# A change to a kernel

A Trainium2 kernel in raw Bass. Each change is traced through the code before it is run; then its result is given, and at the end why.

## The kernel

This version passes the check below. Parts that the changes do not touch are left out, as marked.

~~~python
import concourse.bass as bass
from concourse import mybir
from contextlib import ExitStack
def preact_conv_token_attention(
    nc, x, conv_w, conv_b, bn_g, bn_b, bn_m, bn_v, w_qkvT, b_qkv, w_oT, b_o, ln1_g, ln1_b,
    w1T, b1, w2T, b2, ln2_g, ln2_b, pos, const, out,
):
    f32, bf16, fp16, u32 = mybir.dt.float32, mybir.dt.bfloat16, mybir.dt.float16, mybir.dt.uint32
    ALU, ACT, AX = mybir.AluOpType, mybir.ActivationFunctionType, mybir.AxisListType.X
    B, C, H, _ = x.shape
    HW = H * H
    NB = 128 // C
    G = B // NB
    NH, HD = 8, C // 8
    K, HALF = 192, 96
    KS, DIL = 7, 5
    U = 30
    RQ, BLKS, BW = 30, 6, 5 * H
    XI, RT, RING = 4, 7, 40
    IW = RQ * H
    OUT_T, CUT = 11, (3 * H, 2 * H)
# ... lines 22 to 26 left out
    TOPK_STEPS = 25
# ... lines 28 to 33 left out
    with ctx:
        def sb(name, shape, dt=f32):
            return ctx.enter_context(nc.sbuf_tensor(name, shape, dt))
# ... lines 37 to 39 left out
        def raised(name, per=1, step=1):
            s = ctx.enter_context(nc.semaphore(name))
            counted[s.name] = per, step
            return s
        def upto(s, g, k=None):
            per, step = counted[s.name]
            return step * (per * g + (per if k is None else k + 1))
        NCONST = const.shape[1]
        cst = sb("cst", [128, NCONST])
        at = [0]
# ... lines 50 to 58 left out
        iota_k = take(H, K)
        slot_col = take(HALF, 2)
# ... lines 61 to 69 left out
        w_small = sb("w_small", [128, KS, KS])
        wq = sb("wq", [128, 128])
        wk = sb("wk", [128, 128])
        wv = sb("wv", [128, 128])
        wo = sb("wo", [128, 128])
        w1 = sb("w1", [128, 2, 128])
        w2 = sb("w2", [128, 64])
        qk_bias = sb("qk_bias", [128, 2])
# ... lines 78 to 84 stand in the diff
        imp_b = sb("imp_b", [128, 2 * IW], bf16)
        wgt = sb("wgt", [128, 2, 4 * H])
        res = sb("res", [128, RING * H])
        stats = sb("stats", [128, 28, 6])
        mom = sb("mom", [128, G * NB, 6])
        cvr = sb("cvr", [KS * OUT_T, 2, CW])
        y7 = sb("y7", [H, NB, KS, H])
        yy = sb("yy", [H, NB, H])
# ... lines 93 to 99 stand in the diff
        tb = sb("tb", [H, NB])
        gt = sb("gt", [H, NB, H], bf16)
        eq_cg = sb("eq_cg", [H, 2, NB, H], bf16)
        eq, cg = eq_cg[:, 0], eq_cg[:, 1]
        ce = sb("ce", [H, NB, H])
        tot = sb("tot", [H, 8])
        off = sb("off", [H, 16])
        startend = sb("startend", [H, 2 * NB])
        cs = sb("cs", [H, NB, 112], bf16)
        hot_a = eq_cg[:].rearrange("p a b j -> p (a b j)")[:, 0:NB * K].rearrange("p (b k) -> p b k", k=K)
        hot = sb("hot", [H, NB, K], bf16)
        im = ce
        parts = sb("parts", [H, 3, NB, H], bf16)
        col = sb("col", [HALF, 8])
# ... lines 114 to 119 left out
        tok_t = sb("tok_t", [128, K])
        q_t = sb("q_t", [128, K])
        k_b = sb("k_b", [128, NB, K])
        vpad = sb("vpad", [HALF, 2, NB * NH + 3, 8])
        qm = sb("qm", [128, NH, K])
        pr = sb("pr", [128, 2, 6, K])
        least = sb("least", [128, 2, 2])
        pt = sb("pt", [HALF, 2, 2, 6 * 128])
        o_t = sb("o_t", [128, K])
        rden = sb("rden", [HALF, 2, 4])
        o_tok = sb("o_tok", [HALF, 2, NB, C])
        act_t = sb("act_t", [128, K])
        hid = sb("hid", [128, 2, K])
# ... lines 133 to 139 left out
        tr = pb("tr", [128, 512])
# ... lines 141 to 144 left out
        COUNT, OFFS, TOTS, THR = 440, 468, 476, 484
# ... lines 146 to 162 left out
        cv_w = [raised(f"cv_w{i}", NB, 16) for i in range(2)]
        y7_in = [raised(f"y7_in{b}", 1, 32) for b in range(NB)]
        y_ok = raised("y_ok", NB)
        gelu_ok = raised("gelu_ok")
        imp_ok = raised("imp_ok", 2)
        imp_w = raised("imp_w", 1, 16)
        flat_in = raised("flat_in", 1, 16)
# ... lines 170 to 175 stand in the diff
        tot_ok = raised("tot_ok")
        off_ok = raised("off_ok")
        hot_ok = raised("hot_ok")
        pick_ok = raised("pick_ok")
        pick_rd = raised("pick_rd")
        im_ok = raised("im_ok")
        part_ok = raised("part_ok")
# ... lines 183 to 213 left out
        v2_ok = raised("v2_ok")
        t2_ok = raised("t2_ok")
        scat = raised("scat", 1, 8 * 16)
        rt_in = [raised(f"rt_in{i}", 1, 16) for i in range(RT)]
        ib_in = [raised(f"ib_in{i}", 2, 48) for i in range(2)]
        pad_w = raised("pad_w", 1, 64)
        rt_tr = raised("rt_tr", U)
        ib_ok = raised("ib_ok", U)
        wgt_ok = raised("wgt_ok", U)
        res_ok = raised("res_ok", U)
        fin_ok = raised("fin_ok", U)
        out_w = [raised(f"out_w{i}", 1, 64) for i in range(4)]
        own = {e: ctx.enter_context(nc.semaphore(f"own_{e}")) for e in ("dve", "act", "pool")}
        block = ctx.enter_context(nc.Block())
        LOAD, INTO, MOMENTS, NORMAL = -21, -11, -5, (-3, -2, -1)
        TAPS, SUM, GELU, IMP_OUT, FLAT = (10, 17, 25, 31), (15, 23, 28, 33), 34, 36, 38
        SEARCH, IMP_IN = 40, 58
        MASKS, SCANS, RANKS, HOT, PICK, INDEX = 65, 66, 68, 70, 72, 72
        GATHER, GATHERS = 74, (3, 3, 3, 3, 3, 3, 3, 3)
        REST, SPLIT, PARTS_OUT = 75, (83, 84, 85), 88
        EMBED, PROJECT, SCORES = 82, 86, 87
        MIX, NORM, FEED, NORM2 = SCORES + 27, SCORES + 28, SCORES + 31, SCORES + 34
        SCATTER, BACK = SCORES + 36, SCORES + 42
        IMPB = (BACK - 3, BACK + 1, BACK + 9, BACK + 16)
        SLOTS = range(INTO, U * G + BACK + 2)
        TWO_BANKS = next(g for g in range(G + 1) if U * g + BACK > U * (G - 1) + INTO + U - 1)
        def back_bank(g, u):
            return xb if g >= TWO_BANKS and u % 2 else tr
        def at(slot, first, n=1):
            g, k = (slot - first) // U, (slot - first) % U
            return [(g, k)] if k < n and 0 <= g < G else []
        def images(slot, first, n=1):
            return [(g, b, slot - first - U * g - BASE[b]) for g in range(G) for b in range(NB)
                    if 0 <= slot - first - U * g - BASE[b] < n]
        score_at, turn_at, value_at = {}, {}, {}
        for v, at0 in enumerate((0, 5, 10, 17)):
            for d, ks in enumerate(((0,), (1,), (2,), (3,), (4, 5))):
                score_at[at0 + d] = [6 * v + k for k in ks]
                turn_at[at0 + 2 + d] = [6 * v + k for k in ks]
            for d in range(4):
                value_at[at0 + 5 + d] = (2 * v + d // 2, d % 2)
        rounds = [[] for _ in range(U)]
        round_end = {}
        for b in range(NB):
            for r in range(4):
                slot = BASE[b] + 2 * r
                if 2 * r + 1 < TALL[b]:
                    rounds[slot].append((4 * b + r, 0, 2))
                    rounds[slot + 1].append((4 * b + r, 2, 4))
                    round_end[slot + 1] = 4 * b + r
                else:
                    rounds[slot].append((4 * b + r, 0, 2))
                    rounds[slot].append((4 * b + r, 2, 4))
                    round_end[slot] = 4 * b + r
        def spans(u):
            parts = []
            for r in range(4 * u, 4 * u + 4):
                if parts and parts[-1][0] == r // RQ:
                    parts[-1][2] += H
                else:
                    parts.append([r // RQ, H * (r - 4 * u), H])
            return parts
        loads = [0]
        x_rows = x.rearrange("m c (q r) j -> m c q (r j)", r=5)
        out_rows = out.rearrange("m c (q r) j -> m c q (r j)", r=5)
        def bands(image, s, first, last):
            return image[:, 4 * first + s:min(4 * last, H // 5):4, :]
# ... lines 281 to 287 left out
        def _(sp):
# ... lines 289 to 298 left out
            for b in range(NB):
                q = slice(C * b, C * b + C)
                for n, w in enumerate((wq, wk, wv)):
# ... lines 302 to 309 left out
            for n, v in enumerate((b_qkv[2 * C:3 * C], b_o, ln1_g, ln1_b, b2, ln2_g, ln2_b)):
                load(rep[:, n], v.rearrange("(o p c) -> o p c", o=1, p=1).broadcast_to([HALF, NB, C]))
            for n, v in enumerate((conv_b, bn_g, bn_b, bn_m, bn_v)):
# ... lines 313 to 330 left out
            def imp_parts_in(g, b):
                if b == 0:
                    sp.wait_ge(pad_w, upto(pad_w, 0))
                    sp.wait_ge(parts_w, upto(parts_w, g))
                if b >= 2:
                    sp.wait_ge(ib_ok, upto(ib_ok, g, (RQ * (b - 1) - 1) // 4))
                elif g:
                    sp.wait_ge(ib_ok, upto(ib_ok, g - 1, (RQ * (b + 3) - 1) // 4))
                for q in range(3):
                    sp.dma_start(imp_b[4 * q:4 * q + 4, IW * (b % 2):IW * (b % 2) + IW].rearrange("s (k r) -> s k r", r=BW),
                                 parts_dram[g, q, b].rearrange("(k s r) j -> s k (r j)", s=4, r=5)).then_inc(ib_in[b % 2], 16)
            def out_store(g, o):
                n = 12 * g + o
                sp.wait_ge(fin_ok, upto(fin_ok, g, (10 * o + 9) // 4))
                for s in range(4):
                    dst = bands(out_rows[NB * g + o // 3], s, 2 * (o % 3), 2 * (o % 3) + 2)
                    sp.dma_start(dst, res[C * s:C * s + C, 10 * H * (n % 4):10 * H * (n % 4) + dst.shape[1] * BW
                                          ].rearrange("p (q r) -> p q r", r=BW)).then_inc(out_w[n % 4], 16)
            def round_out(g, r):
                b, q = r // 4, r // 2 % 2
                sp.wait_ge(cv_cp, upto(cv_cp, g, r))
                if g:
                    sp.wait_ge(y7_in[b], upto(y7_in[b], g - 1))
                sp.dma_start(conv_rows[2 * b + q, 0:KS * OUT_T * CW].rearrange("(p x) -> p x", x=CW), cvr[:, q, :]
                             ).then_inc(cv_w[q], 16)
# ... lines 356 to 386 left out
            for s in SLOTS:
# ... lines 388 to 393 left out
                for g, n in at(s, BACK - 2, 2):
                    for u in range(4 * n, min(4 * n + 4, RT)):
                        back_in(g, u)
                for g, n in at(s, BACK + 1, U - RT):
# ... lines 398 to 406 left out
                for g, n in at(s, BACK + 2, U):
# ... lines 408 to 422 left out
        def _(pe):
            mm = nc.tensor.matmul
            def unit_in(g, u):
# ... lines 426 to 432 left out
                elif g:
# ... lines 434 to 436 left out
                bank = tr if g == 0 and u % 2 else xb
# ... lines 438 to 441 left out
            def conv_part(g, r, first, last_z):
                b, q, half = r // 4, r // 2 % 2, r % 2
                m = NB * g + b
                if first == 0:
                    if r:
                        pe.wait_ge(cv_cp, upto(cv_cp, g, r - 1))
                    elif g:
                        pe.wait_ge(cv_cp, upto(cv_cp, g - 1))
                for z in range(first, last_z):
                    blk_in = 2 * q + z
                    pe.wait_ge(xn_ok, upto(xn_ok, g, 3 * b + blk_in // 2))
                    at0 = BW * blk_in + CUT[0] * half
                    last = mm(cv[:, 0:CUT[half]], w_conv[:, 4 * q + z],
                              X[:, m % XI, at0:at0 + CUT[half]], start=z == 0, stop=z == 3)
# ... lines 456 to 459 left out
            def count(g, k):
                for value in backed[-1:]:
                    pe.wait_ge(res_ok, value)
                pe.wait_ge(cnt_ok, upto(cnt_ok, g, k))
                mm(tr[:, COUNT + k:COUNT + k + 1], blk[:], cnt[:], start=True, stop=True).then_inc(cnt_sum, 1)
                searched.append(upto(small_rd, g, k))
            def unit_back(g, u):
                n = U * g + u
                bank = back_bank(g, u)
                if bank is tr:
                    for value in backed[-1:]:
                        pe.wait_ge(res_ok, value)
                    for value in searched[-1:]:
                        pe.wait_ge(small_rd, value)
                    backed.append(upto(res_ok, g, u))
                else:
                    pe.wait_ge(xt_cp, upto(xt_cp, G - 1))
                    for value in backed_xb[-1:]:
                        pe.wait_ge(res_ok, value)
                    backed_xb.append(upto(res_ok, g, u))
                pe.wait_ge(rt_in[n % RT], upto(rt_in[n % RT], n // RT))
                for r in range(4):
                    last = nc.tensor.transpose(bank[:, H * r:H * r + H], rt[0:H, n % RT, 128 * r:128 * r + 128], ident[0:H, 0:H])
                last.then_inc(rt_tr, 1)
            def spread(g, u):
# ... lines 485 to 489 left out
                elif g:
                    pe.wait_ge(wgt_ok, upto(wgt_ok, g - 1))
                at0 = 4 * H * u % (2 * IW)
                mm(ib[:, 0:4 * H], bones[:], imp_b[:, at0:at0 + 4 * H], start=True, stop=True).then_inc(ib_ok, 1)
            def thresholds(g):
                for value in backed[-1:]:
                    pe.wait_ge(res_ok, value)
                searched.append(upto(small_rd, g, TOPK_STEPS))
                pe.wait_ge(tsel_ok, upto(tsel_ok, g))
                mm(tr[0:H, THR:THR + NB], ones[:, 0:H], tsel[:], start=True, stop=True).then_inc(tb_ok, 1)
            def offsets(g):
                for value in backed[-1:]:
                    pe.wait_ge(res_ok, value)
                searched.append(upto(small_rd, g))
                pe.wait_ge(tot_ok, upto(tot_ok, g))
                mm(tr[0:H, OFFS:OFFS + 8], tri, tot[:], start=True, stop=True)
                mm(tr[0:H, TOTS:TOTS + 8], ones[0:H, 0:H], tot[:], start=True, stop=True).then_inc(off_ok, 1)
# ... lines 507 to 530 left out
            def project(g):
# ... lines 532 to 539 left out
                mm(sc[:, 0, 0:K], wq[:], tok_t[:], start=True, stop=True)
                mm(sc[:, 1, 0:K], wk[:], tok_t[:], start=True, stop=True)
# ... lines 542 to 545 left out
            def scores(g, k):
# ... lines 547 to 549 left out
                if b == 0:
                    pe.wait_ge(qm_ok, upto(qm_ok, g, (256 * m + 255) // (2 * K)))
# ... lines 552 to 555 left out
                for t in range(2):
                    last = mm(sc[:, k % 2, K * t:K * t + K], queries[:, 256 * m + 128 * t:256 * m + 128 * t + 128],
# ... lines 558 to 570 left out
            def values(g, unit):
# ... lines 572 to 578 left out
                for kh in range(2):
                    for q in range(4):
                        h = NH * b + 4 * hh + q
                        last = mm(ms[32 * q:32 * q + 32, 0:K], vpad[:, kh, h:h + 4, :].rearrange("p h d -> p (h d)"),
                                  pt[:, unit % 2, kh, K * q:K * q + K], start=kh == 0, stop=kh == 1, skip_group_check=True)
# ... lines 584 to 613 left out
            def feed_in(g):
# ... lines 615 to 618 left out
                for pair in range(2):
                    last = mm(sc[:, 1, K * pair:K * pair + K], w1[:, pair, :], act_t[:], start=True, stop=True)
# ... lines 621 to 630 left out
            for s in SLOTS:
# ... lines 632 to 640 left out
                for g, n in at(s, BACK, U):
                    unit_back(g, n)
# ... lines 643 to 648 left out
                for g, n in at(s, BACK - 1, U):
# ... lines 650 to 674 left out
                for g, n in at(s, SEARCH, TOPK_STEPS):
                    count(g, n)
# ... lines 677 to 687 left out
        def _(act):
            mine = [0]
            A = nc.scalar.activation
            def link(ins):
                mine[0] += 1
                ins.then_inc(own["act"], 1)
                act.wait_ge(own["act"], mine[0])
            def unit_in(g, u):
# ... lines 696 to 701 left out
                bank = tr if g == 0 and u % 2 else xb
# ... lines 703 to 705 left out
                nc.scalar.copy(stats[0:C, 8:16, :], stats[C:2 * C, 0:8, :])
                nc.scalar.copy(stats[0:C, 16:22, :], stats[2 * C:3 * C, 0:6, :])
                nc.scalar.copy(stats[0:C, 22:28, :], stats[3 * C:4 * C, 0:6, :]).then_inc(stat_cp, 1)
            def round_copy(g, r):
                b, q, half = r // 4, r // 2 % 2, r % 2
                act.wait_ge(conv_ok, upto(conv_ok, g, r))
                if half == 0 and (g or b):
# ... lines 713 to 718 stand in the diff
                       scale=bn[:, 5:6], bias=bn[:, 6:7]))
                A(ge[:], ge[:], ACT.Exp, scale=-1.0).then_inc(gelu_ok, 1)
            def unit_back(g, u):
                n = U * g + u
                act.wait_ge(ib_ok, upto(ib_ok, g, u))
                if n >= 2:
                    act.wait_ge(res_ok, upto(res_ok, 0, n - 2))
                for b, at0, w in spans(u):
                    last = A(wgt[:, n % 2, at0:at0 + w], ib[:, at0:at0 + w], ACT.Identity, scale=mom[:, NB * g + b, 2:3],
                             bias=eps_col[:, 1:2])
                last.then_inc(wgt_ok, 1)
            def embed(g):
                act.wait_ge(tokt_ok, upto(tokt_ok, g))
                nc.scalar.copy(tok_t[:], pp[:, 0:K]).then_inc(tokt_cp, 1)
            def project(g):
# ... lines 734 to 737 left out
                A(q_t[:], sc[:, 0, 0:K], ACT.Identity, scale=-HD ** -0.5, bias=qk_bias[:, 0:1]).then_inc(qk_cp, 1)
                for b in range(NB):
                    rows = slice(C * b, C * b + C)
                    last = A(k_b[rows, b, :], sc[rows, 1, 0:K], ACT.Identity, bias=qk_bias[rows, 1:2])
                last.then_inc(qk_cp, 1)
            def exps(g, k):
# ... lines 744 to 747 left out
                elif m == 0 and g:
                    act.wait_ge(pt_tr, upto(pt_tr, g - 1))
                for t in range(2):
                    last = A(pr[:, unit % 2, 2 * m + t, :], sc[:, k % 2, K * t:K * t + K], ACT.Exp,
                             scale=-1.0, bias=least[:, k % 2, t:t + 1])
                last.then_inc(e_ok, 1)
            def turn(g, k):
# ... lines 755 to 758 left out
                elif m == 0 and g:
# ... lines 760 to 762 left out
            def values(g, unit):
# ... lines 764 to 766 left out
                elif g:
                    act.wait_ge(ot_tr, upto(ot_tr, g - 1))
                nc.scalar.copy(o_t[:], ms[:, 0:K]).then_inc(ot_cp, 1)
            def mix(g):
                act.wait_ge(oa_tr, upto(oa_tr, g))
                nc.scalar.copy(act_t[:], ms[:, 256:256 + K]).then_inc(oa_cp, 1)
            def feed(g):
                act.wait_ge(t1_tr, upto(t1_tr, g))
                nc.scalar.copy(act_t[:], ms[:, 256:256 + K]).then_inc(t1_cp, 1)
            def feed_in(g):
                act.wait_ge(h_ok, upto(h_ok, g))
                A(hid[:].rearrange("p a q -> p (a q)"), sc[:, 1, 0:2 * K], ACT.Relu, bias=b1_col[:]).then_inc(h_cp, 1)
            for m in range(1, XI):
                for s in range(4):
                    load_x(act, m, s)
            quadrants(0, 0)
            for s in SLOTS:
                if s == 24:
                    act.wait_ge(ready, 16 * NL)
                    link(nc.scalar.mul(qk_bias[:, 0:1], qk_bias[:, 0:1], -HD ** -0.5))
                for g, n in at(s, SCORES + 1, U):
                    for k in score_at.get(n, []):
                        exps(g, k)
                for g, n in at(s, INTO, U):
                    unit_in(g, n)
                for g, b, n in images(s, MOMENTS):
                    if g or b:
                        quadrants(g, b)
                for g, n in at(s, SCORES, U):
                    for k in turn_at.get(n, [])[0:1]:
                        turn(g, k)
                for g, n in at(s, BACK - 1, U):
                    unit_back(g, n)
                for g, n in at(s, SCORES, U):
                    for k in turn_at.get(n, [])[1:2]:
                        turn(g, k)
                for g, n in at(s, SCORES, U):
                    if n in value_at and value_at[n][1] == 0:
                        values(g, value_at[n][0])
                for g, n in at(s, 0, U):
                    if n in round_end:
                        round_copy(g, round_end[n])
                for g, n in at(s, MIX):
                    mix(g)
                for g, n in at(s, FEED):
                    feed(g)
                for g, n in at(s, FEED + 1):
                    feed_in(g)
                for g, n in at(s, EMBED + 3):
                    embed(g)
                for g, n in at(s, PROJECT):
# ... lines 818 to 823 stand in the diff
            mine = [0]
            def link(ins):
                mine[0] += 1
                ins.then_inc(own["pool"], 1)
                pool.wait_ge(own["pool"], mine[0])
            def normalise(g, b, part):
                m = NB * g + b
                if part == 0:
                    pool.wait_ge(var_ok, upto(var_ok, g, b))
                    link(gp.tensor_tensor(mom[0:C, m, 2:3], mom[0:C, m, 4:5], eps_col[0:C, 0:1], ALU.pow))
                    for q in range(1, NB):
                        last = gp.tensor_copy(mom[C * q:C * q + C, m, :], mom[0:C, m, :])
# ... lines 836 to 840 left out
                gp.tensor_scalar(v, v, mom[:, m, 3:4], mom[:, m, 2:3], ALU.add, ALU.mult).then_inc(xn_ok, 1)
            def split(g, n):
# ... lines 843 to 846 left out
                if n < 2:
                    link(gp.tensor_copy(parts[:, n], im[:]))
                    link(gp.tensor_tensor(im[:], im[:], parts[:, n], ALU.subtract))
# ... lines 850 to 868 left out
                    if g:
                        pool.wait_ge(s_ok, upto(s_ok, g - 1))
                for h in range(2 * pair, 2 * pair + 2):
                    last = gp.tensor_scalar(qm[:, h, :], q_t[:], head_mask[:, h:h + 1], 1.0, ALU.mult, ALU.mult)
                last.then_inc(qm_ok, 1)
            def finish(g, u):
                pool.wait_ge(res_ok, upto(res_ok, g, u))
                first = 4 * H * ((U * g + u) % (RING // 4))
                for b, at0, w in spans(u):
                    v = res[:, first + at0:first + at0 + w]
                    last = gp.tensor_scalar(v, v, 1.0, mom[:, NB * g + b, 0:1], ALU.mult, ALU.add)
                last.then_inc(fin_ok, 1)
            def norm_last(gain, shift, out_v):
                lo, hi = out_v[:, 0:NB], out_v[:, NB:2 * NB]
                link(gp.tensor_tensor(rs[:, 2, :], rs[:, 1, :], power_in, ALU.pow))
                link(gp.tensor_tensor(out_v[:], out_v[:], rs[:, 2, :].unsqueeze(2).to_broadcast([HALF, 8, C]), ALU.mult))
                gp.tensor_tensor(lo, lo, rep[:, gain], ALU.mult)
                link(gp.tensor_tensor(hi, hi, rep[:, gain], ALU.mult))
                gp.tensor_tensor(lo, lo, rep[:, shift], ALU.add)
                return gp.tensor_tensor(hi, hi, rep[:, shift], ALU.add)
            def scatter(g, part):
                pool.wait_ge(t2_ok, upto(t2_ok, g))
                for k in range(2 * part, 2 * part + 2):
                    gp.indirect_dma_start(table[g], bass.IndirectOffsetOnAxis(ap=idx[:, g % 2, 0, k:k + 1], axis=0),
                                          rb[:, k, :], None).then_inc(scat, 16)
            power_in = eps_col[0:HALF, 0:1].broadcast_to([HALF, 8])
            for s in SLOTS:
                if s == 27:
                    pool.wait_ge(dve_set, upto(dve_set, 0, 2))
                    gp.tensor_tensor(bn[:, 7:8], bn[:, 7:8], eps_col[0:H, 0:1], ALU.pow).then_inc(bn_rstd, 1)
                for g, n in at(s, BACK + 1, U):
                    finish(g, n)
                for k, first in enumerate((PROJECT, PROJECT, PROJECT + 1, PROJECT + 2)):
                    for g, n in at(s, first):
                        masked(g, k)
                for g, n in at(s, NORM + 1):
                    pool.wait_ge(v1_ok, upto(v1_ok, g))
                    norm_last(2, 3, ra).then_inc(t1_ok, 1)
                for g, n in at(s, NORM2 + 1):
                    pool.wait_ge(v2_ok, upto(v2_ok, g))
                    link(norm_last(5, 6, rb))
                    gp.tensor_tensor(rb[:], rb[:], tok_x[:, g % 2], ALU.add).then_inc(t2_ok, 1)
                for g, n in at(s, GATHER, len(GATHERS)):
                    for k in range(sum(GATHERS[:n]), sum(GATHERS[:n + 1])):
                        gather(g, k)
                for g, n in at(s, SCATTER, 4):
# ... lines 915 to 922 left out
        def _(dve):
            v = nc.vector
            mine = [0]
            def post(ins):
                mine[0] += 1
                ins.then_inc(own["dve"], 1)
            def sync():
                dve.wait_ge(own["dve"], mine[0])
            def link(ins):
                post(ins)
                sync()
            CHUNKS = (0, 460, 918, 1376, 1834, 2292, 2750, 3026, 3300)
            def piece(m, n):
# ... lines 936 to 942 left out
                else:
                    post(ins)
            def moments(m):
                dve.wait_ge(stat_cp, upto(stat_cp, m // NB, m % NB))
                link(v.bn_aggr(mom[0:C, m, 0:2], stats[0:C].rearrange("p a b -> p (a b)")))
                post(v.tensor_scalar(mom[0:C, m, 3:4], mom[0:C, m, 0:1], -1.0, None, ALU.mult))
                v.tensor_scalar(mom[0:C, m, 4:5], mom[0:C, m, 1:2], EPS, None, ALU.add).then_inc(var_ok, 1)
            def count(g, k):
# ... lines 951 to 965 stand in the diff
                    link(v.tensor_tensor(th[:, 3:4], th[:, 1:2], th[:, 2:3], ALU.add))
            def find_first(g):
                v.tensor_scalar(tsel[:], first_chunk, th[:, 3:4], None, ALU.mult).then_inc(tsel_ok, 1)
            def find_masks(g):
                dve.wait_ge(tb_ok, upto(tb_ok, g))
                v.tensor_copy(tb[:], tr[0:H, THR:THR + NB]).then_inc(small_rd, 1)
                dve.wait_ge(small_rd, upto(small_rd, g, TOPK_STEPS))
# ... lines 973 to 976 left out
                post(v.tensor_tensor(gt[:], imp[:], level, ALU.is_gt))
                post(v.tensor_tensor(eq, imp[:], level, ALU.is_equal))
            def find_greater(g):
                sync()
                for b in range(NB):
                    post(v.tensor_tensor_scan(cg[:, b], gt[:, b], zrow[:], 0.0, ALU.add, ALU.add))
            def find_equal(g):
                sync()
                for b in range(NB):
                    post(v.tensor_tensor_scan(ce[:, b], eq[:, b], zrow[:], 0.0, ALU.add, ALU.add))
                sync()
                link(v.tensor_copy(tot[:, 0:NB], cg[:, :, H - 1]))
                v.tensor_copy(tot[:, NB:2 * NB], ce[:, :, H - 1]).then_inc(tot_ok, 1)
            def find_ranks(g):
                dve.wait_ge(off_ok, upto(off_ok, g))
                post(v.tensor_copy(off[:, 0:8], tr[0:H, OFFS:OFFS + 8]))
                v.tensor_scalar(off[:, 8:12], tr[0:H, TOTS:TOTS + 4], -1.0, float(K), ALU.mult, ALU.add).then_inc(small_rd, 1)
                dve.wait_ge(small_rd, upto(small_rd, g))
                for b in range(NB):
                    post(v.tensor_scalar(ce[:, b], ce[:, b], off[:, 4 + b:5 + b], off[:, 8 + b:9 + b], ALU.add, ALU.min))
                post(v.tensor_tensor(off[:, 12:16], off[:, 4:8], off[:, 8:12], ALU.min))
            def find_places(g):
                sync()
                for b in range(NB):
                    post(v.scalar_tensor_tensor(cs[:, b, 0:H], cg[:, b], off[:, b:b + 1], ce[:, b], op0=ALU.add, op1=ALU.add))
                post(v.tensor_tensor(startend[:, 0:NB], off[:, 0:4], off[:, 12:16], ALU.add))
                sync()
                post(v.tensor_copy(startend[:, NB:2 * NB], cs[:, :, H - 1]))
            def find_hot(g, half):
# ... lines 1006 to 1009 left out
                for b in two:
                    post(v.tensor_scalar(hot_a[:, b], iota_k, startend[:, b:b + 1], None, ALU.is_ge))
                sync()
                for b in two:
                    ins = v.scalar_tensor_tensor(hot[:, b], iota_k, startend[:, NB + b:NB + b + 1], hot_a[:, b],
                                                 op0=ALU.is_lt, op1=ALU.mult)
                    if b < NB - 1:
                        post(ins)
                    else:
                        ins.then_inc(hot_ok, 1)
            def find_rest(g):
                post(v.tensor_tensor(gt[:, :, 1:H], cs[:, :, 1:H], cs[:, :, 0:H - 1], ALU.subtract))
                post(v.tensor_tensor(gt[:, :, 0], cs[:, :, 0], startend[:, 0:NB], ALU.subtract))
                sync()
                v.scalar_tensor_tensor(im[:].rearrange("p b j -> p (b j)"), gt[:].rearrange("p b j -> p (b j)"), 0.5,
                                       imp[:].rearrange("p b j -> p (b j)"), op0=ALU.is_lt, op1=ALU.mult).then_inc(im_ok, 1)
            def find_index(g, half):
                dve.wait_ge(pick_ok, upto(pick_ok, g))
                ranks = sc[0:HALF, half, 0:448].rearrange("p (b j) -> p b j", j=112)
                below = junk[0:HALF].rearrange("p (b j) -> p b j", j=H)
                sync()
                link(v.tensor_scalar(below, ranks[:, :, 0:H], slot_col[:, half:half + 1], None, ALU.is_le))
                post(v.reduce_sum(col[:, NB * half:NB * half + NB], below, AX))
                sync()
                if half == 0:
                    return
                for half in range(2):
                    ks = slice(NB * half, NB * half + NB)
                    ranks = sc[0:HALF, half, 0:448].rearrange("p (b j) -> p b j", j=112)
                    post(v.scalar_tensor_tensor(pixf[:, 2, ks], ranks[:, :, 110], float(H), col[:, ks], op0=ALU.mult, op1=ALU.add))
                    last = v.scalar_tensor_tensor(pixf[:, 0, ks], col[:, ks], 480.0, ranks[:, :, 111], op0=ALU.mult, op1=ALU.add)
                    if half == 0:
                        post(last)
                last.then_inc(pick_rd, 1)
                dve.wait_ge(pick_rd, upto(pick_rd, g))
                sync()
                post(v.tensor_tensor(pixf[:, 0], pixf[:, 0], tab_base, ALU.add))
                post(v.tensor_tensor(pixf[:, 1], pixf[:, 2], imp_base, ALU.add))
# ... lines 1048 to 1051 left out
            def importance_sum(g, b):
                dve.wait_ge(y7_in[b], upto(y7_in[b], g))
                v.reduce_sum(yy[:, b], y7[:, b].rearrange("p k j -> p j k"), AX).then_inc(y_ok, 1)
            def importance(g, n):
# ... lines 1056 to 1058 left out
                link(v.tensor_scalar(yy[:, b], ge[:, b], 1.0, None, ALU.add))
                v.reciprocal(ge[:, b], yy[:, b]).then_inc(imp_ok, 1)
            def diagonals(g):
                eye = ident[0:C, 0:C].unsqueeze(1).to_broadcast([C, NB, C])
                for half, kind in enumerate((0, 2)):
                    last = v.tensor_tensor(diag[:, 128 * half:128 * half + 128].rearrange("p (b c) -> p b c", c=C), eye,
                                           mom[0:C, NB * g:NB * g + NB, kind].unsqueeze(2).to_broadcast([C, NB, C]), ALU.mult)
                    if half == 0:
                        post(last)
                last.then_inc(diag_ok, 1)
            def embed(g):
# ... lines 1070 to 1074 left out
                for half in range(2):
                    ks = slice(NB * half, NB * half + NB)
                    post(v.tensor_tensor(tok[:, ks], tok_x[:, g % 2, ks], m, ALU.subtract))
                sync()
                for half in range(2):
                    ks = slice(NB * half, NB * half + NB)
                    post(v.tensor_tensor(tok[:, ks], tok[:, ks], r, ALU.mult))
                sync()
                link(v.tensor_tensor(tok[:], tok[:], tok_imp[:].unsqueeze(2).to_broadcast([HALF, 8, C]), ALU.mult))
                v.tensor_tensor(tok[:], tok[:], tok_pos[:], ALU.add).then_inc(tok_ok, 1)
            def value_rows(g):
                dve.wait_ge(qkv_ok, upto(qkv_ok, g))
                for half in range(2):
                    last = v.tensor_tensor(vpad[:, half, 0:NB * NH, 0:HD],
                                           ms[0:HALF, 128 * half:128 * half + 128].rearrange("p (h d) -> p h d", d=HD),
                                           rep[:, 0].rearrange("p b (h d) -> p (b h) d", d=HD), ALU.add)
                    if half == 0:
                        post(last)
                last.then_inc(v_cp, 1)
            def least_of(g, k):
# ... lines 1095 to 1097 left out
                elif g:
                    dve.wait_ge(e_ok, upto(e_ok, g - 1))
                v.tensor_reduce(least[:, k % 2], sc[:, k % 2, 0:2 * K].rearrange("p (h q) -> p h q", q=K),
                                AX, ALU.min).then_inc(least_ok, 1)
            def values(g, unit):
# ... lines 1103 to 1105 left out
                link(v.reciprocal(rden[:], o[:, :, :, HD]))
# ... lines 1107 to 1109 left out
            def norm_first(y, bias, res_in, out_v):
                for half in range(2):
                    post(v.tensor_tensor(out_v[:, halves[half]], y[:, halves[half]], rep[:, bias], ALU.add))
                sync()
                link(v.tensor_tensor(out_v[:], out_v[:], res_in[:], ALU.add))
                link(v.reduce_sum(rs[:, 0, :], out_v[:], AX))
                link(v.tensor_scalar(rs[:, 0, :], rs[:, 0, :], 1.0 / C, None, ALU.mult))
                link(v.tensor_tensor(out_v[:], out_v[:], rs[:, 0, :].unsqueeze(2).to_broadcast([HALF, 8, C]), ALU.subtract))
                link(v.tensor_tensor(sq[:], out_v[:], out_v[:], ALU.mult))
                link(v.reduce_sum(rs[:, 3, :], sq[:], AX))
                return v.tensor_scalar(rs[:, 1, :], rs[:, 3, :], 1.0 / C, EPS, ALU.mult, ALU.add)
            def unit_back(g, u):
                n = U * g + u
                dve.wait_ge(rt_tr, upto(rt_tr, g, u))
                dve.wait_ge(wgt_ok, upto(wgt_ok, g, u))
                if 4 * n >= RING:
                    for o in range((4 * n - RING) // 10, (4 * n + 3 - RING) // 10 + 1):
                        dve.wait_ge(out_w[o % 4], upto(out_w[o % 4], o // 4))
                first = 4 * H * (n % (RING // 4))
                for b, at0, w in spans(u):
                    last = v.scalar_tensor_tensor(res[:, first + at0:first + at0 + w], back_bank(g, u)[:, at0:at0 + w],
                                                  mom[:, NB * g + b, 0:1], wgt[:, n % 2, at0:at0 + w],
                                                  op0=ALU.subtract, op1=ALU.mult)
                    if at0 + w < 4 * H:
                        post(last)
                last.then_inc(res_ok, 1)
            for w in (ms, imp_b, w_conv, wq, wk, wv, wo, w1, w2, y7, vpad, zrow, xt, mom, cvr, rs, k_b):
# ... lines 1137 to 1142 stand in the diff
            for n in range(8):
                piece(0, n)
            moments(0)
            dve.wait_ge(cst_in, upto(cst_in, 0))
            dve.wait_ge(w_in, upto(w_in, 0))
            for z in range(8):
                for s in range(4):
                    low = 4 * (z // 4 * 2 + z % 4) + s - OUT_T * (z // 4) - 3
                    t0, t1 = max(0, low), min(OUT_T - 1, low + KS - 1)
                    if t0 <= t1 and 4 * (z // 4 * 2 + z % 4) + s < 2 * OUT_T:
                        q = slice(C * s, C * s + C)
                        taps = w_conv[q, z, 0:KS * OUT_T].rearrange("p (k t) -> p k t", t=OUT_T)
                        post(v.tensor_copy(taps[:, :, t0:t1 + 1], w_small[q, :, t0 - low:t1 - low + 1]))
            post(v.tensor_copy(blk[:], blk_f))
            for b in range(NB):
                post(v.tensor_copy(cs[:, b, 110:112], row_cols))
            sync()
            v.tensor_copy(bones[:], bones_f).then_inc(dve_set, 1)
            for s in SLOTS:
                if s == 26:
                    dve.wait_ge(ready, 16 * NL)
                    link(v.tensor_scalar(bn[:, 7:8], bn[:, 4:5], EPS, None, ALU.add))
                    v.tensor_tensor(bn[:, 6:7], bn[:, 0:1], bn[:, 3:4], ALU.subtract).then_inc(dve_set, 1)
                if s == 29:
                    dve.wait_ge(bn_rstd, upto(bn_rstd, 0))
# ... lines 1168 to 1177 stand in the diff
                    if n in value_at and value_at[n][1]:
                        values(g, value_at[n][0])
                for g, n in at(s, SCORES, U):
                    for k in score_at.get(n, [])[0:1]:
                        least_of(g, k)
                for g, n in at(s, PROJECT + 1):
                    value_rows(g)
                for g, b, n in images(s, INTO, 6):
                    if g or b:
                        for k in ((0, 1), (2,), (3,), (4,), (5,), (6, 7))[n]:
                            piece(NB * g + b, k)
# ... lines 1189 to 1196 stand in the diff
                    find_ranks(g)
                for b in range(NB):
                    for g, n in at(s, SUM[b]):
                        importance_sum(g, b)
                for g, n in at(s, GELU + 1):
                    importance(g, 0)
                for g, n in at(s, MASKS - 1):
# ... lines 1204 to 1233 left out
def constants(H, C, NB, NH, K):
# ... lines 1235 to 1241 left out
    return np.concatenate([wide(a) for a in (
        np.eye(128), np.ones((128, 128)), rows[:, None] < rows[None, :], p[:, None] // 32 == p[None, :] // 32,
        (p[:, None] % C // (C // NH)) == np.arange(NH)[None, :], np.tile(np.arange(K), (H, 1)),
# ... lines 1245 to 1263 left out
    B, C, H, _ = a["x"].shape
# ... lines 1265 to 1280 left out
~~~

## The check

Each version is built for the chip and then run in the instruction-level simulator with its race detector on. The run must end, and the outputs must be finite and agree with the reference within bounds. A version can fail by a data race, a semaphore race, a deadlock, NaN or inf, wrong values, a read of memory that it has not written, or a refusal by the build. The simulator fills memory that was never written with NaN and refuses most reads of bytes that still belong to an earlier tile.

## Change 1, to the kernel above

~~~diff
--- before.py
+++ after.py
@@ -78,7 +78,7 @@
         b1_col = sb("b1_col", [128, 1])
         rep = sb("rep", [HALF, 7, NB, C])
         bn = sb("bn", [H, 8])
-        eps_col = sb("eps_col", [128, 2])
+        eps_col = sb("eps_col", [128, 3])
         X = sb("X", [128, XI, IW])
         xt = sb("xt", [112, 4, 512])
         rt = sb("rt", [112, RT, 512])
@@ -93,7 +93,7 @@
         ge = sb("ge", [H, NB, H])
         imp = sb("imp", [H, NB, H])
         flat = sb("flat", [128, FL])
-        th = sb("th", [128, 4])
+        th = sb("th", [128, 5])
         cnt = sb("cnt", [128, 1], fp16)
         tsel = sb("tsel", [128, NB])
         junk = sb("junk", [128, 4 * H], bf16)
@@ -170,6 +170,7 @@
         imp_in = raised("imp_in", 1, 16)
         cnt_ok = raised("cnt_ok", TOPK_STEPS)
         cnt_sum = raised("cnt_sum", TOPK_STEPS)
+        th_ok = raised("th_ok", TOPK_STEPS - 2)
         small_rd = raised("small_rd", TOPK_STEPS + 2)
         tsel_ok = raised("tsel_ok")
         tb_ok = raised("tb_ok")
@@ -713,6 +714,11 @@
                     act.wait_ge(cv_w[q], upto(cv_w[q], 0, NB * g + b - 1))
                 rows = cvr[:, q, :].rearrange("p (r j) -> p r j", j=H + 15)[:, 3 * half:5 if half else 3, 15:H + 15]
                 nc.scalar.copy(rows, cv[0:KS * OUT_T, 0:CUT[half]].rearrange("p (r j) -> p r j", j=H)).then_inc(cv_cp, 1)
+            def refine(g, k):
+                act.wait_ge(cnt_sum, upto(cnt_sum, g, k))
+                A(th[:, 4:5], tr[:, COUNT + k:COUNT + k + 1], ACT.Sign, bias=eps_col[:, 2:3]).then_inc(small_rd, 1)
+                act.wait_ge(small_rd, upto(small_rd, g, k))
+                A(th[:, 0:1], th[:, 4:5], ACT.Identity, scale=2.0 ** -(k + 2), bias=th[:, 0:1]).then_inc(th_ok, 1)
             def importance(g):
                 act.wait_ge(y_ok, upto(y_ok, g))
                 link(A(ge[:].rearrange("p b j -> p (b j)"), yy[:].rearrange("p b j -> p (b j)"), ACT.Gelu,
@@ -818,6 +824,8 @@
                     project(g)
                 for g, n in at(s, GELU):
                     importance(g)
+                for g, n in at(s, SEARCH, TOPK_STEPS - 2):
+                    refine(g, n)
         @block.gpsimd
         def _(pool):
             gp = nc.gpsimd
@@ -951,15 +959,15 @@
                 if k == 0:
                     dve.wait_ge(flat_in, upto(flat_in, g))
                     link(v.memset(th[:, 0:1], 0.4375 + 0.5))
+                elif k < TOPK_STEPS - 1:
+                    dve.wait_ge(th_ok, upto(th_ok, g, k - 1))
                 v.tensor_scalar(junk[:, 0:FL], flat[:], th[:, 0:1], None, ALU.is_ge, ALU.add, accum_out=cnt[:]).then_inc(cnt_ok, 1)
             def refine(g, k):
                 dve.wait_ge(cnt_sum, upto(cnt_sum, g, k))
                 step = 2.0 ** -(k + 1)
                 v.tensor_scalar(th[:, 1:2], tr[:, COUNT + k:COUNT + k + 1], K - 0.5, step, ALU.is_ge, ALU.mult).then_inc(small_rd, 1)
                 dve.wait_ge(small_rd, upto(small_rd, g, k))
-                if k < TOPK_STEPS - 2:
-                    link(v.tensor_scalar(th[:, 0:1], th[:, 1:2], -step / 2, th[:, 0:1], ALU.add, ALU.add))
-                elif k == TOPK_STEPS - 2:
+                if k == TOPK_STEPS - 2:
                     link(v.scalar_tensor_tensor(th[:, 2:3], th[:, 1:2], -step, th[:, 0:1], op0=ALU.add, op1=ALU.add))
                     link(v.tensor_scalar(th[:, 0:1], th[:, 2:3], step / 2, None, ALU.add))
                 else:
@@ -1137,6 +1145,7 @@
                 post(v.memset(w[:], 0.0))
             post(v.memset(eps_col[:, 0:1], -0.5))
             post(v.memset(eps_col[:, 1:2], 1.0))
+            post(v.memset(eps_col[:, 2:3], 0.5 - K))
             sync()
             v.memset(X[64:128, :, 5 * BW:IW], 0.0).then_inc(x_pad, 1)
             v.memset(vpad[:, :, 0:NB * NH, HD:HD + 1], 1.0).then_inc(dve_set, 1)
@@ -1168,10 +1177,10 @@
                     dve.wait_ge(dve_set, upto(dve_set, 0, 2))
                     link(v.tensor_tensor(bn[:, 5:6], bn[:, 1:2], bn[:, 7:8], ALU.mult))
                     link(v.tensor_scalar(bn[:, 6:7], bn[:, 6:7], bn[:, 5:6], bn[:, 2:3], ALU.mult, ALU.add))
+                for g, n in at(s, BACK, U):
+                    unit_back(g, n)
                 for g, n in at(s, SEARCH, TOPK_STEPS):
                     count(g, n)
-                for g, n in at(s, BACK, U):
-                    unit_back(g, n)
                 for g, n in at(s, GELU + 2):
                     importance(g, 1)
                 for g, n in at(s, SCORES + 1, U):
@@ -1189,8 +1198,8 @@
                 for g, n in at(s, SCORES, U):
                     for k in score_at.get(n, [])[1:2]:
                         least_of(g, k)
-                for g, n in at(s, SEARCH, TOPK_STEPS):
-                    refine(g, n)
+                for g, n in at(s, SEARCH + TOPK_STEPS - 2, 2):
+                    refine(g, TOPK_STEPS - 2 + n)
                 for g, n in at(s, MASKS):
                     find_masks(g)
                 for g, n in at(s, RANKS):
~~~

### Trace

1. Hunks in order.
- `eps_col` grows from 2 to 3 columns.
- `th` grows from 4 to 5 columns.
- New semaphore `th_ok`, `TOPK_STEPS - 2` = 23 increments per group.
- New ScalarE `refine(g, k)`: Sign of `tr[:, COUNT + k]` into `th[:, 4:5]`, raising `small_rd`; then Identity into `th[:, 0:1]`, raising `th_ok`.
- ScalarE loop: `refine` ends each slot from SEARCH, for 23 slots.
- VectorE `count`: waits `th_ok` for k = 1..23.
- VectorE `refine`: the branch for k < 23 is gone.
- New memset of `eps_col[:, 2:3]` to 0.5 - K.
- VectorE `unit_back` moves ahead of `count`.
- VectorE `refine` now runs only for k = 23 and 24.

2. Is the arithmetic the same? The old update for step = 2^-(k+1) is th0 + step - step/2 when the count is at least 191.5, otherwise th0 - step/2. The new one is th0 + Sign(count - 191.5)·2^-(k+2), and step/2 = 2^-(k+2). For k = 0 both move 0.9375 by ±0.25; for k = 11 by ±2^-13; for k = 22 by ±2^-24. The count is an integer, so Sign never sees 0. The Trainium skill gives ACTIVATE as func(scale·in + bias), with per-partition bias, and lists sign at the tightest precision budget. Same steps, so values agree.

3. Operands and first writes. `eps_col[:, 2:3]` is memset and followed by `sync()` on VectorE, before any `count`; ScalarE reads it only after `cnt_sum`, which follows `cnt_ok`. `th[:, 4:5]` is written by Sign and then `act.wait_ge(small_rd, upto(small_rd, g, k))` stands before Identity reads it. `th[:, 0:1]` for k = 0 comes from `link(v.memset(...))`. PSUM input at fp32 and [128,1] biases are legal on ScalarE. The growth is 8 bytes a partition. No NaN source here.

4. Are `th[:, 0:1]` and `cnt` ordered? `count(0)` reads th0 and raises `cnt_ok`; PE waits for it, writes COUNT+0 and raises `cnt_sum`; ScalarE waits, then rewrites th0 and raises `th_ok` to 1. VectorE `count(1)` waits `upto(th_ok, 0, 0)` = 1. A middle trip, k = 12, waits 12; k = 23 waits 23. For k = 24 the test `k < TOPK_STEPS - 1` is false, but th0 was then written by VectorE's own linked `refine(23)`. In group 1, `count(1, 1)` waits 24. The chain also shows PE has read `cnt` before it is rewritten, and that the previous ScalarE read of `th[:, 4:5]` and th0 is complete before the next write. This replaces the removed wait on `cnt_sum` for k < 23.

5. Is `small_rd` still unambiguous with two engines raising it? Per group it has 27 increments: ScalarE gives 1..23, VectorE gives 24 and 25 in `refine`, then 26 in `find_masks` and 27 in `find_ranks`. ScalarE raises 23 and waits for it before `th_ok` 23; VectorE passes `count(23)` only after that, so 24 cannot overtake 23. VectorE waits 24, 25, 26 and 27 itself. Group 1's first Sign needs `cnt_sum` from `count(1, 0)` at slot 70, issued after `find_ranks` at 68 has waited for 27. The increments are a single chain.

6. Does ScalarE's new read collide with VectorE's unit reads in bank `tr`? The Trainium skill says even two reads by different engines of one bank and quadrant collide, so column separation is no defence. PE's `count` waits `backed[-1:]` on `res_ok`, so VectorE's unit read has finished before COUNT is written, and Sign follows that write. PE's next `unit_back` in `tr` waits `searched[-1:]` on `small_rd`, raised by Sign itself. Hence: transposes, VectorE read, count matmul, ScalarE read, next transposes. `thresholds` and `offsets` run at 65 and later, after step 24. Units in `xb` use another tensor. At slot 70 the sequence restarts after `find_ranks`. PE's next count write needs `cnt_ok`, which stands behind `th_ok`. No pair is left unordered in the bank.

7. Could the new handshake form a cycle? In slot s VectorE runs `unit_back`, which needs PE `unit_back` of s, which needs Sign of s-1; then `count` needs `th_ok` of s-1. ScalarE's refine of s-1 needs PE's count of s-1, which needs VectorE's `unit_back` and `count` of s-1. All edges go back a slot or forward within one. ScalarE work ahead of refine: `exps` needs `least_of` a slot earlier; ScalarE `unit_back` at BACK - 1 + n needs `res_ok` of n - 2, at BACK + n - 2, a slot earlier; `importance` at 34 needs sums at 33 or before; `mix`, `feed` and `feed_in` follow their producers. The old VectorE refine also required PE's count of the same slot. No printed line makes ScalarE slot s-1 wait on VectorE slot s. Some waits in `exps`, `turn` and `project` are left out.

8. What did the removed VectorE waits cover besides th? They also showed that `count`'s write to `junk` was complete before later work in the slot. `find_index` writes `junk[0:HALF]` from INDEX = 72, while group g+1 searches at 70 and on. Could `count(g+1, 2)` at 72 still be writing? The final group has no search beside it, so its other posts are covered without refine. For `junk`, both writers are VectorE, which the Trainium skill calls strict FIFO, with a later op held for the drain; the drain is not a fence for reads after writes. The read of `below` is behind its own `link`, which comes after both writes, so it sees the second write. The next `count` waits `th_ok`, and `find_index` ends its reads with `sync()`. Semaphore cover for the write-after-write itself may come from `pick_ok` or from a `piece` post, but the PE placement of the pick and the `find_index` slots are left out. Nobody reads `count`'s `junk` values, only `cnt`. This remains a residual doubt, not a shown fault.

9. Does the moved `unit_back` lose anything? It touches `res`, `wgt`, `mom` and its bank; `count` touches `flat`, `th`, `junk` and `cnt`. They share no bytes, and its waits travel with it. Its `post` entries are counted in the new program order.

10. Weighing. The riskiest new access is ScalarE's read of bank `tr`, closed by `backed[-1:]` on `res_ok` before the count and `searched[-1:]` on `small_rd` before the next transposes. The same-engine rewrite of `junk` is the chief doubt, and a data race would be the form it takes. The forecast is that the version should pass.

Verdict before the run: it passes the check (chance of passing: 75 in 100).

### Result

The version failed with a data race.

~~~text
RaceCondition: Single-core race (core 0)
WRITE(junk) without proper synchronization with prior op WRITE(junk) which is DVE instruction #1534, but this WRITE is only synchronized with DVE instructions through #1532.
Prior Instruction I-19688 : DVE TensorScalarPtr wait:S[th_ok]>=163 out=[dt.bfloat16@junk_set:[[440, 128], [1, 379]], dt.float16@cnt_set:[[1, 128], [1, 1]]] in=[dt.float32@flat_set:[[379, 128], [1, 379]], dt.float32@th_set:[[5, 128], [1, 1]]] op0=AluOpType.is_ge reverse0=False op1=AluOpType.add reverse1=False apply_transpose=False is_tensor_scalar_addr=False is_scalar_tensor_tensor=False is_tensor_tensor_scan=False negate_second_output=False  update:S[cnt_ok]++1
Current Instruction I-19691 : DVE TensorScalarPtr wait:S[own_dve]>=839 out=[dt.bfloat16@junk_set:[[440, 96], [1, 440]]] in=[dt.float32@sc_set:[[1024, 96], [112, 4], [1, 110]], dt.float32@cst_set+694:[[846, 96], [1, 1]]] op0=AluOpType.is_le reverse0=False op1=AluOpType.bypass reverse1=False apply_transpose=False is_tensor_scalar_addr=False is_scalar_tensor_tensor=False is_tensor_tensor_scan=False negate_second_output=False  update:S[own_dve]++1
~~~

## Trying a fix

Step 8 found this pair: `th_ok` 163 = 23·7 + 2 marks `count(7, 2)`, DVE #1534; `find_index`'s `below` write follows, synchronized only through #1532. The repair is to make `find_index` wait for the newest `cnt_ok`, in either half, wherever the left-out slots put it.

~~~diff
--- before.py
+++ after.py
@@ -941,4 +941,5 @@
                 sync()
             CHUNKS = (0, 460, 918, 1376, 1834, 2292, 2750, 3026, 3300)
+            junk_sets = []
             def piece(m, n):
                 if n == 0:
@@ -963,4 +964,5 @@
                     dve.wait_ge(th_ok, upto(th_ok, g, k - 1))
                 v.tensor_scalar(junk[:, 0:FL], flat[:], th[:, 0:1], None, ALU.is_ge, ALU.add, accum_out=cnt[:]).then_inc(cnt_ok, 1)
+                junk_sets.append(upto(cnt_ok, g, k))
             def refine(g, k):
                 dve.wait_ge(cnt_sum, upto(cnt_sum, g, k))
@@ -1034,4 +1036,6 @@
             def find_index(g, half):
                 dve.wait_ge(pick_ok, upto(pick_ok, g))
+                for value in junk_sets[-1:]:
+                    dve.wait_ge(cnt_ok, value)
                 ranks = sc[0:HALF, half, 0:448].rearrange("p (b j) -> p b j", j=112)
                 below = junk[0:HALF].rearrange("p (b j) -> p b j", j=H)
~~~

The wait names the increment raised by the last `count` issued, so its `junk` write is complete before `below` is written, in both halves. The next `count` raises `cnt_ok` only after this wait, and the awaited one depends on nothing later, so neither a semaphore race nor a deadlock should arise. The remaining risk is another same-engine pair in left-out lines that the removed links covered; the tail of group 7, with no search beside it, speaks against one. Chance of passing: 88 in 100.

The patched version passed the check.

The run confirms that waiting for the newest `cnt_ok` orders the two `junk` writes; it was not run on a chip. The patch cures the fault and keeps the ScalarE `refine`. `find_index` gives up starting before the newest `count` has finished, which the shared bytes require. The forecast's "the tail of group 7, with no search beside it" takes group 7 as the last, a guess, since `G` is not printed.

## Why change 1 failed

The rule that decides the case is the message's: between two VectorE instructions too, a second write to the same bytes needs a wait or an explicit drain that covers the first; the engine's program order is not enough. The strict FIFO and the drain that step 8 cites do not settle this: the drain is no data fence, and what has been measured are reads after writes. Whether a chip would be harmed is therefore unclear.

Before the change, VectorE's `refine` waited in the same slot for `cnt_sum`, which follows that slot's `count`. It likely ran ahead of `find_index`, whose call is left out. The replacement, `th_ok`, is awaited only by the next slot's `count`.

The trace in hindsight. Step 8 found the exact pair and let it go: "Nobody reads `count`'s `junk` values, only `cnt`." That does not matter, since a late `count` write could land on `below`. Its "so it sees the second write" is unsupported for the same reason: the `link` shows that the second write is complete, and no wait or drain orders that write behind the first.

The possible `piece` post could be checked. Relative to the searching group the slot is 42, so its own `piece` would need `BASE[b]` between 48 and 53, while `rounds[slot]` keeps `BASE[b]` below 30. The following group's pieces could fit, but the last searching group has none following; that group 7 is the last is inferred, since `G` is not printed. VectorE's `values` does not run then (n = 14), and `unit_back` precedes `count`. No printed post or wait covers the pair; the placement of the pick on PE stays unprinted. The patched version needs neither, because it awaits the `count` itself.

"The final group has no search beside it" missed the group before it. Step 4's "This replaces the removed wait" holds for `th[:, 0:1]` and `cnt`, but not for `junk`: there the replacement comes one slot late.

To carry over. When a wait is taken off an engine, list every buffer that it covered, scratch outputs included, and check each later access to them that conflicts and comes before the replacement wait, above all in the last overlapping group where neighbouring posts have run out.
